# A change to a kernel

A Trainium2 kernel in raw Bass. Each change is traced through the code before it is run; then its result is given, and at the end why.

## The inputs

From the reference program:

~~~python
kernel_name = 'mk_recurrent_d2_jaxref_r8_63f2a5'
~~~

The reference program's inputs, by name, type and shape:

~~~text
L0_attn_x: float32 [2, 1024, 512]
L0_attn_Wq: float32 [512, 16, 32]
L0_attn_bq: float32 [16, 32]
L0_attn_Wk: float32 [512, 16, 8]
L0_attn_bk: float32 [16, 8]
L0_attn_Wv: float32 [512, 16, 8]
L0_attn_bv: float32 [16, 8]
L0_ffn_gate_w: float32 [513, 3]
L0_ffn_gate_b: float32 [3]
L0_ffn_w1: float32 [3, 512, 512]
L0_ffn_b1: float32 [3, 512]
L0_ffn_w2: float32 [3, 512, 512]
L0_ffn_b2: float32 [3, 512]
L1_attn_Wq: float32 [512, 512]
L1_attn_Wk: float32 [128, 512]
L1_attn_Wv: float32 [128, 512]
L1_attn_Wo: float32 [512, 512]
L1_ffn_qweight_gu: uint32 [64, 2752]
L1_ffn_qzeros_gu: uint32 [4, 344]
L1_ffn_scales_gu: float32 [4, 2752]
L1_ffn_g_idx_gu: int32 [512]
L1_ffn_qweight_down: uint32 [172, 512]
L1_ffn_qzeros_down: uint32 [10, 64]
L1_ffn_scales_down: float32 [10, 512]
L1_ffn_g_idx_down: int32 [1376]
~~~

## The kernel

This version passes the check below. Parts that the changes do not touch are left out, as marked.

~~~python
from contextlib import ExitStack
import concourse.bass as bass
from concourse import mybir
F32 = mybir.dt.float32
F32R = mybir.dt.float32r
U32 = mybir.dt.uint32
I32 = mybir.dt.int32
ALU = mybir.AluOpType
ACT = mybir.ActivationFunctionType
AX = mybir.AxisListType
P = 128
B, T, E = 2, 1024, 512
TOKENS = B * T
TILES = TOKENS // P
CH = 512
CHUNKS = TOKENS // CH
TPC = CH // P
KT = E // P
D, H, HKV = 16, 32, 8
G = H // HKV
EXPERTS = 3
EPS = 1e-5
QKV = 3 * D * HKV + EXPERTS + 1
NB = D * HKV
# ... lines 25 to 30 stand in the diff
            return ctx.enter_context(nc.sbuf_tensor(name, shape, dt))
        def sem(name):
            return ctx.enter_context(nc.semaphore(name))
        w1h, w1l = sb("w1h", [P, EXPERTS, KT, E], F32R), sb("w1l", [P, EXPERTS, KT, E], F32R)
        w2h, w2l = sb("w2h", [P, EXPERTS, KT, E], F32R), sb("w2l", [P, EXPERTS, KT, E], F32R)
        w3h, w3l = sb("w3h", [P, KT, QKV], F32R), sb("w3l", [P, KT, QKV], F32R)
        b2p = sb("b2p", [2, EXPERTS, E], F32R)
        ones_r = sb("ones_r", [2, P], F32R)
        b1_sb = sb("b1_sb", [P, EXPERTS, KT])
        ident = sb("ident", [P, P])
        mean_var = sb("mean_var", [P, TILES, 2])
        rstd, nmr = sb("rstd", [P, TILES]), sb("nmr", [P, TILES])
        bias_row = sb("bias_row", [P, B, QKV])
        select = sb("select", [P, B, 2, EXPERTS])
# ... lines 45 to 53 stand in the diff
            b2l = sb0("b2l", [1, EXPERTS, E], F32R)
            gws = sb0("gws", [P, (E + 1) * EXPERTS])
            gbs = sb0("gbs", [P, EXPERTS])
            x0 = sb0("x0", [P, B, E])
            stats = sb0("stats", [P, TILES, 6])
            stats0 = sb0("stats0", [P, B, 6])
            mv0 = sb0("mv0", [P, B, 2])
            rstd0, nmr0 = sb0("rstd0", [P, B]), sb0("nmr0", [P, B])
            neg_half = sb0("neg_half", [P, TILES])
            veps = sb0("veps", [P, TILES + B])
            abs_sum = sb0("abs_sum", [P, TILES])
            strength = sb0("strength", [P, 2, TILES])
            weighed = sb0("weighed", [P, 2, TILES])
            ones = sb0("ones", [P, P])
# ... lines 68 to 99 stand in the diff
                pool.memset(neg_half[:, :], -0.5)
# ... lines 101 to 175 stand in the diff
                    dve.drain().then_inc(stats_done, 1)
                dve.wait_ge(consts, 2)
                dve.wait_ge(qkv_in, 80)
                dve.wait_ge(small_in, 128)
                dve.tensor_reduce(w3f[:, :, 0:NB], qst.rearrange("p k (d g) -> p k d g", g=G), AX.X, ALU.add).then_inc(q_summed, 1)
                for b in range(B):
                    dve.tensor_reduce(bias_row[:, b, 0:NB], bst[:, 0:E].rearrange("p (d g) -> p d g", g=G), AX.X, ALU.add)
                    dve.tensor_copy(bias_row[:, b, NB:3 * NB], bst[:, E:])
                dve.tensor_copy(b2p[0:1], b2st[:, :, :])
                dve.drain()
                dve.tensor_copy(w3h[:, :, :], w3f[:, :, :])
# ... lines 187 to 205 stand in the diff
                dve.drain().then_inc(weighed_done, 1)
                dve.wait_ge(strength_ready, 1)
                dve.tensor_reduce(means[:, :, :], ps[:, :, :].rearrange("p k (b t) -> p k b t", b=B), AX.X, ALU.add)
                dve.drain()
                dve.tensor_scalar(means[:, 1], means[:, 1], 1e-8, None, ALU.add)
# ... lines 211 to 239 left out
        xb = sb("xb", [P, 2, TPC, E])
        xn = sb("xn", [P, TPC, E])
        xth, xtl = sb("xth", [P, KT, CH], F32R), sb("xtl", [P, KT, CH], F32R)
        af = sb("af", [P, 2, CH])
        ah, al = sb("ah", [P, 2, CH], F32R), sb("al", [P, 2, CH], F32R)
        qkv = sb("qkv", [P, TPC, QKV])
        moe = sb("moe", [P, TPC, E])
        pa, pb = sb("pa", [P, D, D, HKV]), sb("pb", [P, D, HKV, D])
        sc, at = sb("sc", [P, D, D]), sb("at", [P, D, D])
        smax, rsum = sb("smax", [P, D]), sb("rsum", [P, D])
        so = sb("so", [P, D, HKV])
        s_sb = sb("s_sb", [P, TPC, D, HKV])
        gl, gexp = sb("gl", [P, TPC, EXPERTS]), sb("gexp", [P, TPC, EXPERTS])
        gt = sb("gt", [P, 6, TPC])
        coef, coef2 = sb("coef", [P, TPC, EXPERTS]), sb("coef2", [P, TPC, EXPERTS])
        bank = ctx.enter_context(nc.psum_tensor("bank", [P, 8, 512], F32))
        xin = [sem(f"xin{u}") for u in range(2)]
        xout = [sem(f"xout{u}") for u in range(2)]
        xn_ready, tp_ready, xth_ready, xtl_ready = sem("xn_ready"), sem("tp_ready"), sem("xth_ready"), sem("xtl_ready")
        qkv_ps, qkv_ready = sem("qkv_ps"), sem("qkv_ready")
        p1_done, redA, sc_ready, exp_done, p2_done, redB = (sem(n) for n in ("p1_done", "redA", "sc_ready", "exp_done", "p2_done", "redB"))
        gl_ready, gexp_ready = sem("gl_ready"), sem("gexp_ready")
        f1_ps, act_ready, split_ready, f2_step, f2_evac = (sem(n) for n in ("f1_ps", "act_ready", "split_ready", "f2_step", "f2_evac"))
        th_ready, th_used, x1_ready = sem("th_ready"), sem("th_used"), sem("x1_ready")
# ... lines 264 to 273 stand in the diff
            sp.sem_inc(x1_ready, 1)
            for u in range(2):
                sp.dma_start(xb[:, u], xv[:, u]).then_inc(xin[u], 16)
            def body(c, u, j):
                sp.wait_ge(x1_ready, c * TPC + 1 + TPC)
                sp.dma_start(x1v[:, bass.ds(c, 1)].rearrange("p c t e -> p (c t) e"), xb[:, u]).then_inc(xout[u], 16)
                sp.wait_ge(xout[u], j * 16 + 16)
            with sp.Fori(0, CHUNKS // 2 - 1) as j:
                for u in range(2):
                    body(j * 2 + u, u, j)
                    sp.dma_start(xb[:, u], xv[:, bass.ds(j * 2 + u + 2, 1)].rearrange("p c t e -> p (c t) e")).then_inc(xin[u], 16)
            for u in range(2):
                c = CHUNKS - 2 + u
                sp.wait_ge(x1_ready, c * TPC + 1 + TPC)
                sp.dma_start(x1v[:, c], xb[:, u]).then_inc(xout[u], 16)
# ... lines 289 to 322 stand in the diff
                    f = (ACT.Tanh, ACT.Gelu, ACT.Silu)[e]
# ... lines 324 to 344 stand in the diff
            dve.sem_inc(redB, 1)
# ... lines 346 to 351 stand in the diff
                dve.drain()
                dve.tensor_reduce(smax[:, :], sc[:, :, :], AX.X, ALU.max)
                dve.drain()
                dve.tensor_tensor(sc[:, :, :], sc[:, :, :], smax[:, :].rearrange("p (d o) -> p d o", o=1).broadcast_to([P, D, D]),
                                  ALU.subtract).then_inc(sc_ready, 1)
            def sums(c, t):
                dve.wait_ge(exp_done, c * TPC + t + 1)
                dve.tensor_reduce(rsum[:, :], at[:, :, :], AX.X, ALU.add)
                dve.drain()
                dve.reciprocal(rsum[:, :], rsum[:, :])
            def mix(c, t):
                dve.wait_ge(p2_done, c * TPC + t + 2)
                dve.tensor_reduce(so[:, :, :], pb[:, :, :, :], AX.X, ALU.add).then_inc(redB, 1)
                dve.drain()
# ... lines 366 to 383 stand in the diff
                dve.tensor_tensor(gl[:, :, :], lg, gt[:, 0].rearrange("p (t o) -> p t o", o=1).broadcast_to([P, TPC, EXPERTS]),
                                  ALU.subtract).then_inc(gl_ready, 1)
                dve.wait_ge(gexp_ready, c + 1)
                dve.tensor_reduce(gt[:, 0], gexp[:, :, :], AX.X, ALU.add)
# ... lines 388 to 397 left out
                dve.tensor_tensor(gt[:, 0], gt[:, 0], gt[:, 5], ALU.add)
                dve.drain()
                dve.reciprocal(gt[:, 1], gt[:, 0])
                dve.drain()
                dve.tensor_tensor(gt[:, 4], gt[:, 4], gt[:, 1], ALU.mult)
                dve.tensor_tensor(gt[:, 5], gt[:, 5], gt[:, 1], ALU.mult)
# ... lines 404 to 497 stand in the diff
FW = [min(P, INTER - n * P) for n in range(FT)]
STEPS = [list(range(n, min(n + 2, FT))) for n in range(0, FT, 2)]
# ... lines 500 to 509 stand in the diff
            body(b * 2 + u, u, b)
def layer1_projections(nc, Wq, Wk, Wv, ident_d, rotate_d, cos_d, sin_d, x1_d, q_scr, k_scr, xth, xtl, v_all):
    with ExitStack() as ctx:
        def sb(name, shape, dt=F32):
# ... lines 514 to 522 left out
        xb, xn = sb("xb", [P, 2, TPC, E]), sb("xn", [P, TPC, E])
        stats, mv = sb("stats", [P, TPC, 6]), sb("mv", [P, TPC, 2])
        neg_half, veps = sb("neg_half", [P, TPC]), sb("veps", [P, TPC])
        rstd, nmr = sb("rstd", [P, TPC]), sb("nmr", [P, TPC])
        qf, qc, qs = sb("qf", [P, 2, CH]), sb("qc", [P, 2, CH]), sb("qs", [P, 2, CH])
        qh, ql = sb("qh", [P, 2, CH], F32R), sb("ql", [P, 2, CH], F32R)
        bank = ctx.enter_context(nc.psum_tensor("c_bank", [P, 8, 512], F32))
        w_in, ident_in, table_in = sem("w_in"), sem("ident_in"), sem("table_in")
        xin = [sem(f"xin{u}") for u in range(2)]
        q_out = [sem(f"q_out{u}") for u in range(2)]
        w_tp, w_hi, w_lo = sem("w_tp"), sem("w_hi"), sem("w_lo")
        stats_done, stats_seen, rstd_done, xn_ready = sem("stats_done"), sem("stats_seen"), sem("rstd_done"), sem("xn_ready")
        tp_ready, xth_ready, xtl_ready = sem("tp_ready"), sem("xth_ready"), sem("xtl_ready")
# ... lines 536 to 713 left out
def layer1_ffn(nc, qw_gu, qz_gu, sc_gu, gi_gu, qw_d, qz_d, sc_d, gi_d, shift_d, lane_shift_d, row_d, s_gu_scr, z_gu_scr,
               xth, xtl, acc):
    with ExitStack() as ctx:
        def sb(name, shape, dt=F32):
# ... lines 718 to 725 left out
            def sb0(name, shape, dt=F32):
                return c0.enter_context(nc.sbuf_tensor("e_" + name, shape, dt))
            def sem0(name):
                return c0.enter_context(nc.semaphore("e_" + name))
# ... lines 730 to 801 left out
        bank = ctx.enter_context(nc.psum_tensor("d_bank", [P, 8, 512], F32))
# ... lines 803 to 805 left out
        f1_ps, silu_ready, h_ready, hh_ready, hl_ready = (sem(n) for n in ("f1_ps", "silu_ready", "h_ready", "hh_ready", "hl_ready"))
# ... lines 807 to 843 left out
            def scales(s):
                if s > 0:
                    sp.wait_ge(w_ready, 6 * s + 1)
                tiles = STEPS[s]
                f0, w = tiles[0] * P, sum(FW[n] for n in tiles)
                for scr, dst in ((s_gu_scr, sz), (z_gu_scr, zz)):
                    sp.dma_start(dst[:, s % 2, :, 0:w].bitcast(F32), scr.rearrange("r (h f) -> r h f", h=2)[:, :, f0:f0 + w]).then_inc(sz_in, 16)
# ... lines 851 to 898 left out
            def product(s, b, u, n):
                k, v, rows = tile(s, b, u, n), slot(s, u, n), FW[STEPS[s][n]]
                dve.wait_ge(silu_ready, k + 1)
                dve.tensor_tensor(hs[0:rows, v], hs[0:rows, v], bank[0:rows, 2 * v + 1], ALU.mult).then_inc(h_ready, 1)
                dve.wait_ge(hh_ready, k + 1)
                dve.tensor_tensor(hl[0:rows, v], hs[0:rows, v], hh[0:rows, v].bitcast(F32), ALU.subtract).then_inc(hl_ready, 1)
            def gather(s, b, u):
                for t in range(TPC):
                    dve.wait_ge(f2_ps, (b * 2 + u) * TPC + (s * TILES + t + 2))
                    a = flat(acc[:, bass.ds((b * 2 + u) * TPC + t, 1), :])
                    if s == 0:
                        dve.tensor_copy(a, bank[:, 4 + t]).then_inc(acc_ready, 1)
                    else:
                        dve.tensor_tensor(a, a, bank[:, 4 + t], ALU.add).then_inc(acc_ready, 1)
# ... lines 913 to 1053 left out
ITEMS = [(h, q, at, min(CH, (q + 1) * P - at)) for h in range(HG) for q in range(QB) for at in range(0, (q + 1) * P, CH)]
TURN_MAXIMA = 8
# ... lines 1056 to 1062 left out
    at = (c - TURN_MAXIMA) % NC
# ... lines 1064 to 1079 left out
def layer1_attention(nc, ident_d, mask_d, minus_d, q_scr, k_scr, v_all, ctx_sb):
    with ExitStack() as ctx:
        def sb(name, shape, dt=F32):
# ... lines 1083 to 1087 left out
        qst = sb("qst", [P, STACKS, 2, T], F32R)
# ... lines 1089 to 1096 left out
        bank = ctx.enter_context(nc.psum_tensor("f_bank", [P, 8, 512], F32))
# ... lines 1098 to 1205 left out
            def turn(n, h):
                act.wait_ge(av_done, n * NU + (QPH if h == 0 else NU) + 2)
                act.wait_ge(spare_ps, (use_of(n - 1, "turn half") if h == 0 else use_of(n, "turn the group before")) + 1)
                act.activation(ctxt[:, h], sum_bank, ACT.Copy).then_inc(ctxt_ready, 1)
# ... lines 1210 to 1322 left out
            def turn(g, h, number, v):
                n = g[0]
                pe.wait_ge(spare_free, number + 1)
                pe.wait_ge(ctxt_ready, n * HALF + h + 2)
                for b in range(QPH):
                    mm = pe.transpose(spare[v][:, b * P:b * P + P], ctxt[:, h, b * P:b * P + P], ident[:, :])
                mm.then_inc(spare_ps, 1)
# ... lines 1330 to 1349 left out
            def tail(g, number):
                weighed(g, NU - 1)
                turn(g, 1, number, number % SPARE)
# ... lines 1353 to 1360 left out
def layer1_output(nc, Wo, ident_d, x1_d, ctx_sb, acc, out):
    with ExitStack() as ctx:
        def sb(name, shape, dt=F32):
# ... lines 1364 to 1372 left out
        bank = ctx.enter_context(nc.psum_tensor("g_bank", [P, 8, 512], F32))
        w_in, x_in = sem("w_in"), sem("x_in")
# ... lines 1375 to 1381 left out
        def tiles(eng, body):
            with eng.Fori(0, TILES // 2) as j:
                for u in range(2):
                    body(j * 2 + u, u, j)
# ... lines 1386 to 1391 left out
            def body(t, u, j):
                sp.wait_ge(out_ready, t + 1)
                sp.dma_start(outv[:, bass.ds(t, 1)].rearrange("p t e -> p (t e)"),
                             x1[:, bass.ds(t, 1)].rearrange("p t e -> p (t e)")).then_inc(y_out[u], 16)
# ... lines 1396 to 1411 left out
            def body(t, u, j):
                act.wait_ge(ct_tp, t + 3)
                act.wait_ge(proj_ps, t + 1)
                act.activation(cth[:, u], k4(bank[:, u]), ACT.Copy).then_inc(cth_ready, 1)
            tiles(act, body)
        @block.vector
        def _(dve):
            for o in range(KT):
                dve.wait_ge(w_hi, o + 1)
                dve.tensor_tensor(wol[:, :, o * P:o * P + P], k4(bank[:, o % 2]), woh[:, :, o * P:o * P + P].bitcast(F32),
                                  ALU.subtract).then_inc(w_lo, 1)
            dve.sem_inc(ctl_ready, 2)
            dve.wait_ge(x_in, 16)
            def body(t, u, j):
                dve.wait_ge(cth_ready, t + 1)
                dve.tensor_tensor(ctl[:, u], k4(bank[:, u]), cth[:, u].bitcast(F32), ALU.subtract).then_inc(ctl_ready, 1)
                dve.wait_ge(proj_ps, t + 3)
                a = flat(acc[:, bass.ds(t, 1)])
                x = flat(x1[:, bass.ds(t, 1)])
                dve.scalar_tensor_tensor(out=a, in0=bank[:, 2 + u], scalar=0.5, in1=a, op0=ALU.mult, op1=ALU.mult).then_inc(read_ps, 1)
                dve.drain()
                dve.tensor_tensor(x, x, a, ALU.add).then_inc(out_ready, 1)
            dve.sem_inc(read_ps, 2)
            tiles(dve, body)
        @block.tensor
        def _(pe):
            pe.sem_inc(proj_ps, 2)
            pe.wait_ge(w_in, 32)
            for o in range(KT):
                if o >= 2:
                    pe.wait_ge(w_lo, o - 1)
                for k in range(KT):
# ... lines 1444 to 1461 stand in the diff
        layer0(nc, i["L0_attn_x"], i["L0_attn_Wq"], i["L0_attn_bq"], i["L0_attn_Wk"], i["L0_attn_bk"], i["L0_attn_Wv"],
               i["L0_attn_bv"], i["L0_ffn_gate_w"], i["L0_ffn_gate_b"], i["L0_ffn_w1"], i["L0_ffn_b1"], i["L0_ffn_w2"],
               i["L0_ffn_b2"], i["ident_d"], i["strength_d"], x1_d)
    q_scr = nc.dram_tensor("q_scr", [B * HKV * G, 3, D, T], F32).ap()
    k_scr = nc.dram_tensor("k_scr", [B * HKV, 3, D, T], F32).ap()
    s_gu_scr = nc.dram_tensor("s_gu_scr", [2 * SG, 2 * INTER], F32).ap()
    z_gu_scr = nc.dram_tensor("z_gu_scr", [SG, 2 * INTER], F32).ap()
    with nc.sbuf_tensor("acc", [P, TILES, E], F32) as acc, nc.sbuf_tensor("v_all", [P, NG, T // P, 2 * D], F32) as v_all:
        with nc.sbuf_tensor("xth1", [P, KT, TOKENS], F32R) as xth, nc.sbuf_tensor("xtl1", [P, KT, TOKENS], F32R) as xtl:
# ... lines 1471 to 1475 left out
        with nc.sbuf_tensor("ctx_sb", [P, NG, T // P, HG * D], F32) as ctx_sb:
# ... lines 1477 to 1498 left out
        first = m % D < D // 2
# ... lines 1500 to 1522 left out
~~~

## The check

Each version is built for the chip and then run in the instruction-level simulator with its race detector on. The run must end, and the outputs must be finite and agree with the reference within bounds. A version can fail by a data race, a semaphore race, a deadlock, NaN or inf, wrong values, a read of memory that it has not written, or a refusal by the build. The simulator fills memory that was never written with NaN and refuses most reads of bytes that still belong to an earlier tile.

## Change 1, to the kernel above

~~~diff
--- before.py
+++ after.py
@@ -25,6 +25,10 @@
 VISION = int(T * 0.3)
 def flat(ap):
     return ap.rearrange("p a b -> p (a b)")
+def three(pe, out, wh, wl, mh, ml, first, last):
+    pe.matmul(out, wh, ml, start=first, stop=False)
+    pe.matmul(out, wl, mh, start=False, stop=False)
+    return pe.matmul(out, wh, mh, start=False, stop=last)
 def layer0(nc, x, Wq, bq, Wk, bk, Wv, bv, gate_w, gate_b, w1, b1, w2, b2, ident_d, strength_d, x1_d):
     with ExitStack() as ctx:
         def sb(name, shape, dt=F32):
@@ -45,9 +49,10 @@
         with ExitStack() as c0:
             def sb0(name, shape, dt=F32):
                 return c0.enter_context(nc.sbuf_tensor(name, shape, dt))
+            WB = 3
             xall = sb0("xall", [P, B, TILES // B, E])
-            wst = sb0("wst", [P, 2, KT, E])
-            qst = wst[:, 1]
+            wst = sb0("wst", [P, WB, KT, E])
+            qst = wst[:, WB - 1]
             w3f = sb0("w3f", [P, KT, QKV])
             bst = sb0("bst", [P, E + 2 * NB])
             b2st = sb0("b2st", [1, EXPERTS, E])
@@ -68,32 +73,44 @@
             means = sb0("means", [P, 2, B])
             ratio = sb0("ratio", [P, B])
             logits0 = sb0("logits0", [P, B, EXPERTS])
-            prod0 = sb0("prod0", [P, E])
+            prod0 = flat(w3f[:, :, :])[:, 0:E]
             ge = sb0("ge", [P, B, 3])
             rank = sb0("rank", [P, B, EXPERTS])
             ps = c0.enter_context(nc.psum_tensor("ps0", [P, 2, TILES], F32))
             def sem0(name):
                 return c0.enter_context(nc.semaphore(name))
             x_in = [sem0(f"x_in{b}") for b in range(B)]
-            w_in = [sem0(f"w_in{u}") for u in range(2)]
+            w_in = [sem0(f"w_in{u}") for u in range(WB)]
             small_in, qkv_in, x0_in = sem0("small_in"), sem0("qkv_in"), sem0("x0_in")
             stats_done, rstd_done, abs_done = sem0("stats_done"), sem0("rstd_done"), sem0("abs_done")
             stats0_done, rstd0_done, xn0_done = sem0("stats0_done"), sem0("rstd0_done"), sem0("xn0_done")
             weighed_done, strength_ready = sem0("weighed_done"), sem0("strength_ready")
-            hi_done, lo_done, consts, q_summed, b2_split, b2_in = sem0("hi_done"), sem0("lo_done"), sem0("consts"), sem0("q_summed"), sem0("b2_split"), sem0("b2_in")
+            lo_done = [sem0(f"lo_done{u}") for u in range(WB)]
+            hi_done, consts, q_summed, b2_split, b2_in = (sem0(n) for n in ("hi_done", "consts", "q_summed", "b2_split", "b2_in"))
             block = c0.enter_context(nc.Block())
             BT = TILES // B
+            POOL_LOWS, DVE_LOWS = (0, 3), (1, 2, 4, 5)
+            def low_parts(eng, numbers):
+                for n in numbers:
+                    eng.wait_ge(hi_done, n + 1)
+                    e = n // 2
+                    eng.tensor_tensor((w1l, w2l)[n % 2][:, e], wst[:, n % WB], (w1h, w2h)[n % 2][:, e].bitcast(F32),
+                                      ALU.subtract).then_inc(lo_done[n % WB], 1)
             @block.sync
             def _(sp):
                 for b in range(B):
                     sp.dma_start(xall[:, b], x[b].rearrange("(t p) e -> p t e", p=P)).then_inc(x_in[b], 16)
                 for n in range(2 * EXPERTS):
                     w, e = (w1, w2)[n % 2], n // 2
-                    if n == 1:
+                    if n == WB - 1:
                         sp.wait_ge(q_summed, 1)
-                    if n >= 2:
-                        sp.wait_ge(lo_done, n - 1)
-                    sp.dma_start(wst[:, n % 2], w[e].rearrange("(k p) f -> p k f", p=P)).then_inc(w_in[n % 2], 16)
+                    if n >= WB:
+                        sp.wait_ge(lo_done[n % WB], n // WB)
+                    sp.dma_start(wst[:, n % WB], w[e].rearrange("(k p) f -> p k f", p=P)).then_inc(w_in[n % WB], 16)
+                    if n == WB - 1:
+                        sp.wait_ge(b2_split, 1)
+                        sp.dma_start(b2p[1:2], b2l[:, :, :]).then_inc(b2_in, 16)
+                sp.wait_ge(b2_in, 16)
             @block.gpsimd
             def _(pool):
                 pool.memset(ones[:, :], 1.0).then_inc(consts, 1)
@@ -101,75 +118,72 @@
                 pool.memset(ones_r[:, :].bitcast(F32), 1.0)
                 pool.memset(w3f[:, :, QKV - 1:QKV], 0.0).then_inc(consts, 1)
                 pool.memset(bias_row[:, :, QKV - 1:QKV], 0.0)
-                pool.dma_start(x0[:, :, :], x[:, 0:1, :].rearrange("b o e -> o b e").broadcast_to([P, B, E])).then_inc(x0_in, 16)
-                pool.dma_start(gws[:, :], gate_w.rearrange("(o a) e -> o (a e)", o=1).broadcast_to([P, (E + 1) * EXPERTS])).then_inc(small_in, 16)
-                pool.dma_start(gbs[:, :], gate_b.rearrange("(o e) -> o e", o=1).broadcast_to([P, EXPERTS])).then_inc(small_in, 16)
-                for n, v in enumerate((bq, bk, bv)):
-                    at = (0, E, E + NB, E + 2 * NB)
-                    pool.dma_start(bst[:, at[n]:at[n + 1]],
-                                   v.rearrange("(o d) h -> o (d h)", o=1).broadcast_to([P, at[n + 1] - at[n]])).then_inc(small_in, 16)
-                pool.dma_start(strength[:, :, :], strength_d).then_inc(small_in, 16)
-                pool.dma_start(b2st[:, :, :], b2.rearrange("(o e) f -> o e f", o=1)).then_inc(small_in, 16)
-                pool.dma_start(b1_sb[:, :, :], b1.rearrange("e (k p) -> p e k", p=P), allow_slow_non_contiguous=True).then_inc(small_in, 16)
-                pool.wait_ge(b2_split, 1)
-                pool.dma_start(b2p[1:2], b2l[:, :, :]).then_inc(b2_in, 16)
                 pool.drain()
-                pool.wait_ge(stats0_done, 1)
-                pool.tensor_scalar(veps[:, TILES:], mv0[:, :, 1], EPS, None, ALU.add)
-                pool.drain()
-                pool.tensor_tensor(rstd0[:, :], veps[:, TILES:], neg_half[:, 0:B], ALU.pow)
-                pool.drain()
-                pool.tensor_tensor(nmr0[:, :], mv0[:, :, 0], rstd0[:, :], ALU.mult)
-                pool.drain()
-                pool.tensor_scalar(nmr0[:, :], nmr0[:, :], -1.0, None, ALU.mult).then_inc(rstd0_done, 1)
+                def scales(ve, half, mean, var, r, m, done):
+                    pool.tensor_scalar(ve, var, EPS, None, ALU.add)
+                    pool.drain()
+                    pool.tensor_tensor(r, ve, half, ALU.pow)
+                    pool.drain()
+                    pool.tensor_tensor(m, mean, r, ALU.mult)
+                    pool.drain()
+                    pool.tensor_scalar(m, m, -1.0, None, ALU.mult).then_inc(done, 1)
                 for b in range(B):
+                    if b == 1:
+                        pool.wait_ge(stats0_done, 1)
+                        scales(veps[:, TILES:], neg_half[:, 0:B], mv0[:, :, 0], mv0[:, :, 1], rstd0[:, :], nmr0[:, :], rstd0_done)
                     tiles = slice(b * BT, b * BT + BT)
                     pool.wait_ge(stats_done, b + 1)
-                    pool.tensor_scalar(veps[:, tiles], mean_var[:, tiles, 1], EPS, None, ALU.add)
-                    pool.drain()
-                    pool.tensor_tensor(rstd[:, tiles], veps[:, tiles], neg_half[:, tiles], ALU.pow)
-                    pool.drain()
-                    pool.tensor_tensor(nmr[:, tiles], mean_var[:, tiles, 0], rstd[:, tiles], ALU.mult)
-                    pool.drain()
-                    pool.tensor_scalar(nmr[:, tiles], nmr[:, tiles], -1.0, None, ALU.mult).then_inc(rstd_done, 1)
-                pool.wait_ge(b2_in, 16)
+                    scales(veps[:, tiles], neg_half[:, tiles], mean_var[:, tiles, 0], mean_var[:, tiles, 1], rstd[:, tiles],
+                           nmr[:, tiles], rstd_done)
+                low_parts(pool, POOL_LOWS)
             @block.scalar
             def _(act):
+                act.dma_start(x0[:, :, :], x[:, 0:1, :].rearrange("b o e -> o b e").broadcast_to([P, B, E])).then_inc(x0_in, 16)
                 act.dma_start(ident[:, :], ident_d).then_inc(qkv_in, 16)
                 act.dma_start(qst, Wq.rearrange("(k p) d h -> p k (d h)", p=P)).then_inc(qkv_in, 16)
                 act.dma_start(w3f[:, :, NB:2 * NB], Wk.rearrange("(k p) d h -> p k (d h)", p=P)).then_inc(qkv_in, 16)
                 act.dma_start(w3f[:, :, 2 * NB:3 * NB], Wv.rearrange("(k p) d h -> p k (d h)", p=P)).then_inc(qkv_in, 16)
                 act.dma_start(w3f[:, :, 3 * NB:3 * NB + EXPERTS],
                               gate_w[0:E].rearrange("(k p) e -> p k e", p=P)).then_inc(qkv_in, 16)
-                act.wait_ge(x0_in, 16)
-                act.wait_ge(rstd0_done, 1)
-                for b in range(B):
-                    act.activation(x0[:, b], x0[:, b], ACT.Identity, bias=nmr0[:, b:b + 1],
-                                   scale=rstd0[:, b:b + 1]).then_inc(xn0_done, 1)
+                act.dma_start(gws[:, :], gate_w.rearrange("(o a) e -> o (a e)", o=1).broadcast_to([P, (E + 1) * EXPERTS])).then_inc(small_in, 16)
+                act.dma_start(gbs[:, :], gate_b.rearrange("(o e) -> o e", o=1).broadcast_to([P, EXPERTS])).then_inc(small_in, 16)
+                for n, v in enumerate((bq, bk, bv)):
+                    at = (0, E, E + NB, E + 2 * NB)
+                    act.dma_start(bst[:, at[n]:at[n + 1]],
+                                   v.rearrange("(o d) h -> o (d h)", o=1).broadcast_to([P, at[n + 1] - at[n]])).then_inc(small_in, 16)
+                act.dma_start(strength[:, :, :], strength_d).then_inc(small_in, 16)
+                act.dma_start(b2st[:, :, :], b2.rearrange("(o e) f -> o e f", o=1)).then_inc(small_in, 16)
+                act.dma_start(b1_sb[:, :, :], b1.rearrange("e (k p) -> p e k", p=P), allow_slow_non_contiguous=True).then_inc(small_in, 16)
                 for n in range(2 * EXPERTS):
-                    act.wait_ge(w_in[n % 2], 16 * (n // 2 + 1))
-                    act.activation((w1h, w2h)[n % 2][:, n // 2], wst[:, n % 2], ACT.Copy).then_inc(hi_done, 1)
-                    if n in (1, 3):
-                        b = n // 2
-                        act.wait_ge(rstd_done, b + 1)
+                    if n < B:
+                        act.wait_ge(rstd_done, n + 1)
                         with act.Fori(0, BT) as t:
-                            tile = flat(xall[:, b, bass.ds(t, 1), :])
+                            tile = flat(xall[:, n, bass.ds(t, 1), :])
                             act.activation(tile, tile, ACT.Abs,
-                                           bias=nmr[:, bass.ds(t + b * BT, 1)], scale=rstd[:, bass.ds(t + b * BT, 1)],
-                                           accum_out=abs_sum[:, bass.ds(t + b * BT, 1)]).then_inc(abs_done, 1)
+                                           bias=nmr[:, bass.ds(t + n * BT, 1)], scale=rstd[:, bass.ds(t + n * BT, 1)],
+                                           accum_out=abs_sum[:, bass.ds(t + n * BT, 1)]).then_inc(abs_done, 1)
+                    act.wait_ge(w_in[n % WB], 16 * (n // WB + 1))
+                    act.activation((w1h, w2h)[n % 2][:, n // 2], wst[:, n % WB], ACT.Copy).then_inc(hi_done, 1)
+                    if n == 1:
+                        act.wait_ge(x0_in, 16)
+                        act.wait_ge(rstd0_done, 1)
+                        for b in range(B):
+                            act.activation(x0[:, b], x0[:, b], ACT.Identity, bias=nmr0[:, b:b + 1],
+                                           scale=rstd0[:, b:b + 1]).then_inc(xn0_done, 1)
             @block.vector
             def _(dve):
-                dve.wait_ge(x0_in, 16)
                 for b in range(B):
-                    dve.bn_stats(stats0[:, b], x0[:, b])
-                dve.drain()
-                for b in range(B):
-                    dve.bn_aggr(mv0[:, b], stats0[:, b])
-                dve.drain().then_inc(stats0_done, 1)
-                for b in range(B):
+                    if b == 1:
+                        dve.wait_ge(x0_in, 16)
+                        for bb in range(B):
+                            dve.bn_stats(stats0[:, bb], x0[:, bb])
+                        dve.drain()
+                        for bb in range(B):
+                            dve.bn_aggr(mv0[:, bb], stats0[:, bb])
+                        dve.drain().then_inc(stats0_done, 1)
                     dve.wait_ge(x_in[b], 16)
-                    with dve.Fori(0, BT) as t:
-                        dve.bn_stats(stats[:, bass.ds(t + b * BT, 1), :], flat(xall[:, b, bass.ds(t, 1), :]))
+                    for t in range(b * BT, b * BT + BT):
+                        dve.bn_stats(stats[:, t], xall[:, b, t - b * BT])
                     dve.drain()
                     for t in range(b * BT, b * BT + BT):
                         dve.bn_aggr(mean_var[:, t], stats[:, t])
@@ -187,19 +201,15 @@
                 dve.tensor_tensor(b2l[:, :, :], b2st[:, :, :], b2p[0:1].bitcast(F32), ALU.subtract).then_inc(b2_split, 1)
                 dve.drain()
                 dve.tensor_tensor(w3l[:, :, :], w3f[:, :, :], w3h[:, :, :].bitcast(F32), ALU.subtract)
-                for n in range(2 * EXPERTS):
-                    dve.wait_ge(hi_done, n + 1)
-                    e = n // 2
-                    dve.tensor_tensor((w1l, w2l)[n % 2][:, e], wst[:, n % 2], (w1h, w2h)[n % 2][:, e].bitcast(F32),
-                                      ALU.subtract).then_inc(lo_done, 1)
+                low_parts(dve, DVE_LOWS[:2])
                 dve.wait_ge(xn0_done, B)
                 gview = gws[:, 0:E * EXPERTS].rearrange("p (a e) -> p e a", e=EXPERTS)
                 for b in range(B):
                     for e in range(EXPERTS):
-                        dve.tensor_tensor(prod0[:, :], x0[:, b], gview[:, e], ALU.mult)
+                        dve.tensor_tensor_reduce(prod0, x0[:, b], gview[:, e], 1.0, 0.0, ALU.mult, ALU.add,
+                                                 logits0[:, b, e:e + 1])
                         dve.drain()
-                        dve.tensor_reduce(logits0[:, b, e:e + 1], prod0[:, :], AX.X, ALU.add)
-                        dve.drain()
+                low_parts(dve, DVE_LOWS[2:])
                 dve.wait_ge(abs_done, TILES)
                 for k in range(2):
                     dve.tensor_tensor(weighed[:, k], strength[:, k], abs_sum[:, :], ALU.mult)
@@ -264,10 +274,16 @@
         NF = EXPERTS * KT
         x1v = x1_d.rearrange("(c t p) e -> p c t e", p=P, t=TPC)
         xv = x.rearrange("b (c t p) e -> p (b c) t e", p=P, t=TPC)
-        def chunks(eng, body):
-            with eng.Fori(0, CHUNKS // 2) as j:
-                for u in range(2):
-                    body(j * 2 + u, u, j)
+        def chunk(j, k):
+            return j * 2 + k, k % 2, j + k // 2
+        def chunks(eng, head, body, tail):
+            head(chunk(0, 0))
+            body(chunk(0, 0), None, chunk(0, 1))
+            with eng.Fori(0, CHUNKS // 2 - 1) as j:
+                for k in (1, 2):
+                    body(chunk(j, k), chunk(j, k - 1), chunk(j, k + 1))
+            body(chunk(0, CHUNKS - 1), chunk(0, CHUNKS - 2), None)
+            tail(chunk(0, CHUNKS - 1))
         block = ctx.enter_context(nc.Block())
         @block.sync
         def _(sp):
@@ -289,34 +305,53 @@
                 sp.wait_ge(xout[u], 16 * (CHUNKS // 2))
         @block.gpsimd
         def _(pool):
-            def body(c, u, j):
-                for t in range(TPC):
-                    pool.wait_ge(qkv_ready, c * TPC + t + 1)
-                    pool.wait_ge(redA, c * TPC + t + 1)
-                    q = qkv[:, t, 0:NB].rearrange("p (d o h) -> p d o h", o=1, h=HKV).broadcast_to([P, D, D, HKV])
-                    k = qkv[:, t, NB:2 * NB].rearrange("p (o e h) -> p o e h", o=1, h=HKV).broadcast_to([P, D, D, HKV])
-                    pool.tensor_tensor(pa[:, :, :, :], q, k, ALU.mult).then_inc(p1_done, 1)
+            def scores(now, t):
+                c = now[0]
+                pool.wait_ge(qkv_ready, c * TPC + t + 1)
+                pool.wait_ge(redA, c * TPC + t + 1)
+                q = qkv[:, t, 0:NB].rearrange("p (d o h) -> p d o h", o=1, h=HKV).broadcast_to([P, D, D, HKV])
+                k = qkv[:, t, NB:2 * NB].rearrange("p (o e h) -> p o e h", o=1, h=HKV).broadcast_to([P, D, D, HKV])
+                pool.tensor_tensor(pa[:, :, :, :], q, k, ALU.mult).then_inc(p1_done, 1)
+            def body(now, before, after):
+                c = now[0]
+                scores(now, 0)
+                for t in range(TPC):
+                    if t + 1 < TPC:
+                        scores(now, t + 1)
                     pool.wait_ge(exp_done, c * TPC + t + 1)
                     pool.wait_ge(redB, c * TPC + t + 1)
                     a = at[:, :, :].rearrange("p d (o e) -> p d o e", o=1).broadcast_to([P, D, HKV, D])
                     v = qkv[:, t, 2 * NB:3 * NB].rearrange("p (o e h) -> p o h e", o=1, h=HKV).broadcast_to([P, D, HKV, D])
                     pool.tensor_tensor(pb[:, :, :, :], a, v, ALU.mult).then_inc(p2_done, 1)
-            chunks(pool, body)
+            chunks(pool, lambda now: None, body, lambda now: None)
         @block.scalar
         def _(act):
             act.sem_inc(p2_done, 1)
-            def body(c, u, j):
-                act.wait_ge(xin[u], j * 16 + 16)
-                for t in range(TPC):
+            def normalize(now, t):
+                c, u, turns = now
+                if t == 0:
+                    act.wait_ge(xin[u], turns * 16 + 16)
                     act.wait_ge(tp_ready, c * TPC + 1)
-                    act.activation(xn[:, t], xb[:, u, t], ACT.Identity, bias=nmr[:, bass.ds(c * TPC + t, 1)],
-                                   scale=rstd[:, bass.ds(c * TPC + t, 1)]).then_inc(xn_ready, 1)
+                act.activation(xn[:, t], xb[:, u, t], ACT.Identity, bias=nmr[:, bass.ds(c * TPC + t, 1)],
+                               scale=rstd[:, bass.ds(c * TPC + t, 1)]).then_inc(xn_ready, 1)
+            def high_parts(now):
+                c = now[0]
                 act.wait_ge(f1_ps, c * NF + 1)
-                act.wait_ge(qkv_ps, c * TPC + 1)
                 for t in range(TPC):
                     act.wait_ge(tp_ready, c * TPC + t + 2)
                     act.activation(xth[:, :, t * P:t * P + P], bank[:, t % 2].rearrange("p (k q) -> p k q", k=KT),
                                    ACT.Copy).then_inc(xth_ready, 1)
+            def gate_tanh(now, t):
+                c = now[0]
+                act.wait_ge(f2_evac, (c * EXPERTS + 2) * TPC + t + 2)
+                act.wait_ge(th_used, c * TPC + t + 1)
+                act.activation(bank[:, t % 2], moe[:, t], ACT.Tanh, scale=0.5).then_inc(th_ready, 1)
+            def head(now):
+                for t in range(TPC):
+                    normalize(now, t)
+                high_parts(now)
+            def body(now, before, after):
+                c = now[0]
                 act.wait_ge(gl_ready, c + 1)
                 act.activation(gexp[:, :, :], gl[:, :, :], ACT.Exp).then_inc(gexp_ready, 1)
                 for e in range(EXPERTS):
@@ -324,21 +359,24 @@
                     for n in range(KT):
                         m = e * KT + n
                         act.wait_ge(f1_ps, c * NF + m + 2)
-                        act.wait_ge(f2_step, c * NF + m)
-                        if m < 2:
-                            act.wait_ge(th_used, c * TPC + 2)
+                        act.wait_ge(f2_step, c * NF + m + 1)
                         act.activation(af[:, m % 2], bank[:, 2 + m % 2], f, bias=b1_sb[:, e, n:n + 1])
                         act.activation(ah[:, m % 2], bank[:, 2 + m % 2], f, bias=b1_sb[:, e, n:n + 1]).then_inc(act_ready, 1)
-                        if m % 3 == 0:
+                        if before is not None and m < TPC:
+                            gate_tanh(before, m)
+                        if m % 3 == 1:
                             t = m // 3
                             act.wait_ge(sc_ready, c * TPC + t + 1)
                             act.wait_ge(p2_done, c * TPC + t + 1)
                             act.activation(at[:, :, :], sc[:, :, :], ACT.Exp, scale=D ** -0.5).then_inc(exp_done, 1)
-                for t in range(TPC):
-                    act.wait_ge(f2_evac, c * EXPERTS * TPC + 2 * TPC + t + 2)
-                    act.wait_ge(th_used, c * TPC + t + 1)
-                    act.activation(af[:, t % 2], moe[:, t], ACT.Tanh, scale=0.5).then_inc(th_ready, 1)
-            chunks(act, body)
+                        if after is not None and m >= NF - TPC:
+                            normalize(after, m - (NF - TPC))
+                if after is not None:
+                    high_parts(after)
+            def tail(now):
+                for t in range(TPC):
+                    gate_tanh(now, t)
+            chunks(act, head, body, tail)
         @block.vector
         def _(dve):
             dve.sem_inc(redA, 1)
@@ -346,6 +384,11 @@
             dve.sem_inc(f2_evac, 1)
             dve.sem_inc(th_used, 2)
             dve.sem_inc(split_ready, 1)
+            def low_part(now, t):
+                c = now[0]
+                dve.wait_ge(xth_ready, c * TPC + t + 1)
+                dve.tensor_tensor(xtl[:, :, t * P:t * P + P], bank[:, t % 2].rearrange("p (k q) -> p k q", k=KT),
+                                  xth[:, :, t * P:t * P + P].bitcast(F32), ALU.subtract).then_inc(xtl_ready, 1)
             def scores(c, t):
                 dve.wait_ge(p1_done, c * TPC + t + 1)
                 dve.tensor_reduce(sc[:, :, :], pa[:, :, :, :], AX.X, ALU.add).then_inc(redA, 1)
@@ -366,18 +409,8 @@
                 dve.scalar_tensor_tensor(out=s_sb[:, t], in0=so[:, :, :], scalar=0.5,
                                          in1=rsum[:, :].rearrange("p (d o) -> p d o", o=1).broadcast_to([P, D, HKV]),
                                          op0=ALU.mult, op1=ALU.mult)
-            def body(c, u, j):
-                dve.wait_ge(qkv_ps, c * TPC + 1)
-                dve.wait_ge(f1_ps, c * NF + 1)
-                for t in range(TPC):
-                    dve.wait_ge(xth_ready, c * TPC + t + 1)
-                    dve.tensor_tensor(xtl[:, :, t * P:t * P + P], bank[:, t % 2].rearrange("p (k q) -> p k q", k=KT),
-                                      xth[:, :, t * P:t * P + P].bitcast(F32), ALU.subtract).then_inc(xtl_ready, 1)
-                for t in range(TPC):
-                    dve.wait_ge(qkv_ps, c * TPC + t + 2)
-                    dve.tensor_tensor(qkv[:, t], bank[:, t % 2, 0:QKV], flat(bias_row[:, bass.ds(j, 1), :]),
-                                      ALU.add).then_inc(qkv_ready, 1)
-                dve.drain()
+            def gate(now):
+                c, _, b = now
                 lg = qkv[:, :, 3 * NB:3 * NB + EXPERTS]
                 dve.tensor_reduce(gt[:, 0], lg, AX.X, ALU.max)
                 dve.drain()
@@ -404,94 +437,121 @@
                 dve.drain()
                 for i, dst in enumerate((coef, coef2)):
                     val = gt[:, 4 + i].rearrange("p (t o) -> p t o", o=1).broadcast_to([P, TPC, EXPERTS])
-                    chosen = flat(select[:, bass.ds(j, 1), i, :]).rearrange("p (o e) -> p o e", o=1).broadcast_to([P, TPC, EXPERTS])
+                    chosen = flat(select[:, bass.ds(b, 1), i, :]).rearrange("p (o e) -> p o e", o=1).broadcast_to([P, TPC, EXPERTS])
                     dve.tensor_tensor(dst[:, :, :], val, chosen, ALU.mult)
                 dve.drain()
                 dve.tensor_tensor(coef[:, :, :], coef[:, :, :], coef2[:, :, :], ALU.add)
-                scores(c, 0)
+                dve.drain()
+            def gather(c, e):
+                for t in range(TPC):
+                    dve.wait_ge(f2_step, c * NF + (e + 1) * KT + 3)
+                    if e == 0:
+                        dve.tensor_scalar(moe[:, t], bank[:, 4 + t], coef[:, t, 0:1], None, ALU.mult).then_inc(f2_evac, 1)
+                    else:
+                        dve.scalar_tensor_tensor(out=moe[:, t], in0=bank[:, 4 + t], scalar=coef[:, t, e:e + 1],
+                                                 in1=moe[:, t], op0=ALU.mult, op1=ALU.add).then_inc(f2_evac, 1)
+            def finish(now, t):
+                c, u, _ = now
+                dve.wait_ge(th_ready, c * TPC + t + 1)
+                dve.scalar_tensor_tensor(out=moe[:, t], in0=bank[:, t % 2], scalar=1.0, in1=moe[:, t],
+                                         op0=ALU.add, op1=ALU.mult).then_inc(th_used, 1)
+                dve.drain()
+                m4 = moe[:, t].rearrange("p (a g) -> p a g", g=G)
+                s4 = s_sb[:, t].rearrange("p d (h o) -> p (d h) o", o=1).broadcast_to([P, NB, G])
+                dve.tensor_tensor(m4, m4, s4, ALU.mult)
+                dve.drain()
+                dve.tensor_tensor(xb[:, u, t], xb[:, u, t], moe[:, t], ALU.add).then_inc(x1_ready, 1)
+            def head(now):
+                for t in range(TPC):
+                    low_part(now, t)
+            def body(now, before, after):
+                c, u, b = now
+                for t in range(TPC):
+                    dve.wait_ge(qkv_ps, c * TPC + t + 2)
+                    dve.tensor_tensor(qkv[:, t], bank[:, t % 2, 0:QKV], flat(bias_row[:, bass.ds(b, 1), :]),
+                                      ALU.add).then_inc(qkv_ready, 1)
+                dve.drain()
+                gate(now)
                 for m in range(NF):
-                    e = m // KT
+                    e, t = m // KT, m // 3
                     dve.wait_ge(act_ready, c * NF + m + 1)
                     dve.tensor_tensor(al[:, m % 2], af[:, m % 2], ah[:, m % 2].bitcast(F32), ALU.subtract).then_inc(split_ready, 1)
-                    t = m // 3
-                    if m % 3 == 0:
-                        sums(c, t)
-                    if m % 3 == 1:
-                        mix(c, t)
-                    if m % 3 == 2 and t < TPC - 1:
-                        scores(c, t + 1)
-                    if (m % KT == 1 and e > 0) or m == NF - 1:
-                        ee = e - 1 if m < NF - 1 else e
-                        for t in range(TPC):
-                            dve.wait_ge(f2_step, c * NF + (ee + 1) * KT + 2)
-                            if ee == 0:
-                                dve.tensor_scalar(moe[:, t], bank[:, 4 + t], coef[:, t, 0:1], None, ALU.mult).then_inc(f2_evac, 1)
-                            else:
-                                dve.scalar_tensor_tensor(out=moe[:, t], in0=bank[:, 4 + t], scalar=coef[:, t, ee:ee + 1],
-                                                         in1=moe[:, t], op0=ALU.mult, op1=ALU.add).then_inc(f2_evac, 1)
-                for t in range(TPC):
-                    dve.wait_ge(th_ready, c * TPC + t + 1)
-                    dve.scalar_tensor_tensor(out=moe[:, t], in0=af[:, t % 2], scalar=1.0, in1=moe[:, t],
-                                             op0=ALU.add, op1=ALU.mult).then_inc(th_used, 1)
-                    dve.drain()
-                    m4 = moe[:, t].rearrange("p (a g) -> p a g", g=G)
-                    s4 = s_sb[:, t].rearrange("p d (h o) -> p (d h) o", o=1).broadcast_to([P, NB, G])
-                    dve.tensor_tensor(m4, m4, s4, ALU.mult)
-                    dve.drain()
-                    dve.tensor_tensor(xb[:, u, t], xb[:, u, t], moe[:, t], ALU.add).then_inc(x1_ready, 1)
-            chunks(dve, body)
+                    if m % KT == 0 and e > 0:
+                        gather(c, e - 1)
+                    if m < TPC and before is not None:
+                        finish(before, m)
+                    if m == NF - 1 and after is not None:
+                        low_part(after, 0)
+                        low_part(after, 1)
+                    (scores, sums, mix)[m % 3](c, t)
+                if after is not None:
+                    low_part(after, 2)
+                    low_part(after, 3)
+                gather(c, EXPERTS - 1)
+            def tail(now):
+                for t in range(TPC):
+                    finish(now, t)
+            chunks(dve, head, body, tail)
         @block.tensor
         def _(pe):
             pe.sem_inc(tp_ready, 1)
             pe.sem_inc(qkv_ps, 1)
             pe.sem_inc(f1_ps, 1)
-            pe.sem_inc(f2_step, 2)
-            def three(out, wh, wl, mh, ml, first, last):
-                pe.matmul(out, wh, ml, start=first, stop=False)
-                pe.matmul(out, wl, mh, start=False, stop=False)
-                return pe.matmul(out, wh, mh, start=False, stop=last)
-            def second_product(c, m):
-                e, n = m // KT, m % KT
-                pe.wait_ge(split_ready, c * NF + m + 2)
-                if n == 0:
-                    pe.wait_ge(f2_evac, (c * EXPERTS + e) * TPC + 1)
-                for t in range(TPC):
-                    out = bank[:, 4 + t]
-                    if n == 0:
-                        pe.matmul(out, ones_r[:, :], b2p[:, e], start=True, stop=False)
-                    mm = three(out, ah[:, m % 2, t * P:t * P + P], al[:, m % 2, t * P:t * P + P], w2h[:, e, n], w2l[:, e, n],
-                               False, n == KT - 1)
-                mm.then_inc(f2_step, 1)
-            def body(c, u, j):
-                pe.wait_ge(split_ready, c * NF + 1)
-                for t in range(TPC):
+            pe.sem_inc(f2_step, 3)
+            def turn(now, tiles):
+                c = now[0]
+                for t in tiles:
                     pe.wait_ge(xn_ready, c * TPC + t + 1)
                     if t >= 2:
                         pe.wait_ge(xtl_ready, c * TPC + t - 1)
                     for k in range(KT):
                         mm = pe.transpose(bank[:, t % 2, k * P:k * P + P], xn[:, t, k * P:k * P + P], ident[:, :])
                     mm.then_inc(tp_ready, 1)
-                pe.wait_ge(xtl_ready, c * TPC + TPC)
-                for t in range(TPC):
+            def project(now):
+                c = now[0]
+                for t in range(TPC):
+                    if t == 0:
+                        pe.wait_ge(xtl_ready, c * TPC + TPC)
                     if t >= 2:
                         pe.wait_ge(qkv_ready, c * TPC + t - 1)
                     for k in range(KT):
-                        mm = three(bank[:, t % 2, 0:QKV], xth[:, k, t * P:t * P + P], xtl[:, k, t * P:t * P + P],
+                        mm = three(pe, bank[:, t % 2, 0:QKV], xth[:, k, t * P:t * P + P], xtl[:, k, t * P:t * P + P],
                                    w3h[:, k], w3l[:, k], k == 0, k == KT - 1)
                     mm.then_inc(qkv_ps, 1)
-                for m in range(NF + 1):
-                    if m < NF:
-                        e, n = m // KT, m % KT
-                        if m >= 2:
-                            pe.wait_ge(act_ready, c * NF + m - 1)
-                        for k in range(KT):
-                            mm = three(bank[:, 2 + m % 2], w1h[:, e, k, n * P:n * P + P], w1l[:, e, k, n * P:n * P + P],
-                                       xth[:, k], xtl[:, k], k == 0, k == KT - 1)
-                        mm.then_inc(f1_ps, 1)
+            def first_product(c, m):
+                e, n = m // KT, m % KT
+                if m >= 2:
+                    pe.wait_ge(act_ready, c * NF + m - 1)
+                for k in range(KT):
+                    mm = three(pe, bank[:, 2 + m % 2], w1h[:, e, k, n * P:n * P + P], w1l[:, e, k, n * P:n * P + P],
+                               xth[:, k], xtl[:, k], k == 0, k == KT - 1)
+                mm.then_inc(f1_ps, 1)
+            def second_product(c, m):
+                e, n = m // KT, m % KT
+                pe.wait_ge(split_ready, c * NF + m + 2)
+                if n == 0:
+                    pe.wait_ge(f2_evac, (c * EXPERTS + e) * TPC + 1)
+                for t in range(TPC):
+                    out = bank[:, 4 + t]
+                    if n == 0:
+                        pe.matmul(out, ones_r[:, :], b2p[:, e], start=True, stop=False)
+                    mm = three(pe, out, ah[:, m % 2, t * P:t * P + P], al[:, m % 2, t * P:t * P + P], w2h[:, e, n], w2l[:, e, n],
+                               False, n == KT - 1)
+                mm.then_inc(f2_step, 1)
+            def body(now, before, after):
+                c = now[0]
+                project(now)
+                for m in range(NF):
+                    first_product(c, m)
+                    if m == NF - 1 and after is not None:
+                        pe.wait_ge(th_used, c * TPC + 2)
+                        turn(after, (0, 1))
                     if m >= 1:
                         second_product(c, m - 1)
-                pe.wait_ge(qkv_ready, c * TPC + TPC)
-            chunks(pe, body)
+                if after is not None:
+                    turn(after, (2, 3))
+                second_product(c, NF - 1)
+            chunks(pe, lambda now: turn(now, range(TPC)), body, lambda now: None)
 INTER = 1376
 SG, SD = 4, 10
 FT = (INTER + P - 1) // P
@@ -500,10 +560,6 @@
 QKT = 2 * NB + E
 NG = B * HKV
 NBITS, PACK = 4, 8
-def three(pe, out, wh, wl, mh, ml, first, last):
-    pe.matmul(out, wh, ml, start=first, stop=False)
-    pe.matmul(out, wl, mh, start=False, stop=False)
-    return pe.matmul(out, wh, mh, start=False, stop=last)
 def chunk_pairs(eng, body):
     with eng.Fori(0, CHUNKS // 2) as b:
         for u in range(2):
@@ -1444,18 +1500,26 @@
                     mm = pe.transpose(bank[:, o % 2, k * P:k * P + P], wn[:, o, k * P:k * P + P], ident[:, :])
                 mm.then_inc(w_tp, 1)
             pe.wait_ge(w_lo, KT)
-            def body(t, u, j):
+            def turn(t, u):
                 pe.wait_ge(ct_ready, t + 1)
                 pe.wait_ge(ctl_ready, t + 1)
                 for k in range(KT):
                     mm = pe.transpose(bank[:, u, k * P:k * P + P], ct[:, u, k * P:k * P + P], ident[:, :])
                 mm.then_inc(ct_tp, 1)
+            def product(t, u):
                 pe.wait_ge(ctl_ready, t + 3)
                 pe.wait_ge(read_ps, t + 1)
                 for k in range(KT):
                     mm = three(pe, bank[:, 2 + u], cth[:, u, k], ctl[:, u, k], woh[:, k], wol[:, k], k == 0, k == KT - 1)
                 mm.then_inc(proj_ps, 1)
-            tiles(pe, body)
+            turn(0, 0)
+            with pe.Fori(0, TILES // 2 - 1) as j:
+                for u in range(2):
+                    turn(j * 2 + u + 1, 1 - u)
+                    product(j * 2 + u, u)
+            turn(TILES - 1, 1)
+            product(TILES - 2, 0)
+            product(TILES - 1, 1)
 def program(nc, i, out, x1=None):
     x1_d = nc.dram_tensor("x1_d", [TOKENS, E], F32).ap() if x1 is None else x1
     if x1 is None:
~~~

### Trace

1. Hunks in order.
 - `three` moves to module level and takes `pe`.
 - `wst` goes from 2 to WB = 3 slots, and `qst` becomes slot 2.
 - `prod0` becomes a view of `w3f`. `w_in` and `lo_done` become three semaphores each.
 - `low_parts` splits the low-part subtraction: Pool takes 0 and 3, DVE takes 1, 2, 4, 5.
 - SP takes the `b2p[1:2]` DMA. The small loads and `x0` move from the Pool queue to the ACT queue.
 - Pool's scale code becomes `scales`. ACT's Abs runs before the copies. DVE's `stats0` moves after batch 0.
 - `tensor_tensor_reduce` replaces multiply plus reduce.
 - `chunks` becomes head/body/tail. All five engines' main bodies are skewed, tanh goes to banks 0/1, and `f2_step` starts at 3.
 - `layer1_output` on PE is skewed by one tile.

2. Space, in bytes per partition.
 - Outer: four weight arrays 98304, w3h/w3l 12416, b2p 6144, ones_r 512, b1_sb 48, ident 512, mean_var 128, rstd/nmr 128, bias_row 3104, select 48. Sum 121344.
 - Inner: xall 32768, wst 24576, w3f 6208, bst 3072, b2st 6144, b2l 6144, gws 6156, gbs 12, x0 4096, stats 384, stats0 48, mv0/rstd0/nmr0 32, neg_half/veps/abs_sum 200, strength/weighed 256, ones 512, means/ratio/logits0/ge/rank 96. Sum 90704.
 - Total 212048. The Trainium skill gives about 208 KiB usable, so roughly 800 bytes remain. Rounding the small tensors to 32 bytes adds about 240. It fits; a separate `prod0` of 2048 would not have.

3. Does `prod0` clobber live `w3f`? Its readers are DVE's `w3h` copy and the `w3l` subtract, both earlier in the same queue. DVE is strict FIFO by the skill, and two `low_parts` instructions stand between. The DMA and memset writers were waited for through `qkv_in` 80 and `consts` 2. This is write-after-read on one in-order engine, and `w3f` has no later reader in the printed lines.

4. Weight ring.
 - n=0 and n=1 load freely; n=2 waits `q_summed`, since `qst` is slot 2.
 - n=3 waits `lo_done[0]` >= 1 (Pool's low 0). n=4 waits `lo_done[1]` >= 1 and n=5 waits `lo_done[2]` >= 1, both from DVE.
 - Each low part waits `hi_done`, so ACT's read is covered too. Each `lo_done[u]` has one incrementing engine.
 - ACT n=3 waits `w_in[0]` >= 32, that is, the second load.

5. Could setup deadlock? DVE does batch 0 stats, so Pool gives `rstd_done` 1, and ACT runs Abs 0 and copy 0. DVE then does `stats0` and batch 1. Pool does `rstd0_done`, then `rstd_done` 2. ACT does n=1, then x0. DVE reaches `q_summed` and `b2_split` needing only loads that wait for nothing on SP, and `consts` from Pool's first memsets. SP's wait on `b2_split` comes after n=2 is issued, and DVE's low 2 needs only n=2. Pool's low 0 follows its scales. No cycle.

6. Moved loads: `small_in` counts gws, gbs, three biases, strength, b2st and b1, so 8 × 16 = 128, matching the wait. They are plain copies, legal on ACT's HWDGE. `neg_half` is followed by `pool.drain()` before use. ACT's in-place x0 write waits `rstd0_done`, itself after DVE's drained `stats0_done`.

7. New operands: Pool's subtract has SBUF operands only. Its output is F32R, as DVE's is; the Trainium skill does not say that Pool differs here. The positional order of `tensor_tensor_reduce` is plausible: scale, scalar, two ops, accumulator. The next access follows a drain.

8. Chunk indices, CHUNKS = 4: the loop runs once (j=0) with k=1, 2. The bodies are 0, (1; 0, 2), (2; 1, 3), 3. Slots are 0, 1, 0, 1 and the third field 0, 0, 1, 1, which is both the load turn and the batch. Correct.

9. PE in body c: project, first products, with second m-1 after first m.
 - `ah[m % 2]` is reused when `f1_ps` shows first product m done. The skill says matmuls complete in order, and second m-2 precedes it, so the `f2_step` wait (count m-2) need not cover it alone.
 - `gather` waits c*12+(e+1)*4+3; with 3 initial that is exactly the expert's four products.
 - Bank 4 to 7 reuse waits `f2_evac` count (c*3+e)*4, all earlier gathers.

10. Banks 0/1, the riskiest sharing.
 - Tanh of the earlier chunk writes them after ACT's `gl_ready` wait, which follows DVE's four qkv evacuations and drain.
 - Tanh t waits `th_used` >= c*4+t+1; with 2 initial that is finish t-2.
 - PE's `turn(after, (0, 1))` waits `th_used` >= c*4+2, all finishes through chunk c-1.
 - At c=0 that wait passes at once. Is qkv then evacuated? `first_product(0, 11)` waited `act_ready`, downstream of `gl_ready`, so yes; this replaces the removed `qkv_ready` wait.
 - Turns 2 and 3 wait `xtl_ready`, and project waits for all four.

11. `xth`/`xtl` overwrite: `high_parts(after)` waits `f1_ps` (c+1)*12+1, all first products and therefore project. `low_part` follows `xth_ready`, so DVE's removed waits are inherited through ACT. `xn` reuse waits all previous turns.

12. End of body c for deadlock. ACT normalizes at m=8..11, PE turns 0/1, ACT high 0/1, DVE splits m=11 then low 0/1, PE turns 2/3. `second_product(c, 11)` waits only for that split. DVE does mix 3, low 2/3, then gather 2 on `f2_step`. `mix(c, 3)` needs Pool's p2, which needs ACT's exponent at m=10, which needs DVE's scores at m=9. All earlier. It proceeds.

13. Start of body c: ACT m=0 signals `act_ready` before tanh 0; DVE m=0 splits, finishes 0, then scores 0. ACT m=1 does tanh 1, then exp 0 on `sc_ready`. Tanh 2 needs finish 0. Pool's extra early `scores` waits `redA`, so `pa` is free. Progresses.

14. Does `mix` overwrite `s_sb` before `finish(before)`? Mix 0 is at m=2, after finish 0 at m=0; mix 1 is at m=5, after finish 3. `moe` is overwritten by gather 0 at m=4, after all four finishes. `coef` is rewritten after the previous final gather, with a drain added. `xb` for chunk 2 loads after chunk 0's store, which completes in body 1 m<4, before normalization at m=8.

15. `layer1_output`: turns 0, then 1..14 in the loop, then 15; products 0..13, then 14, 15. `turn(t+1)` needs ctl t-1, which needs product t-2 and turn t-1, both earlier. `product(t)` needs ctl t, which needs product t-1. The producer of `ct_ready` is in lines left out, so its wait cannot be checked.

16. No failing order was found. The riskiest new access is tanh/transposes sharing banks 0 and 1, closed by `pe.wait_ge(th_used, c * TPC + 2)` and ACT's `gl_ready` wait. Remaining doubts are the margin of roughly 800 bytes, Pool's F32R write and the unseen `ct` producer. The forecast is a pass.

Verdict before the run: it passes the check (chance of passing: 83 in 100).

### Result

The version was refused by the build.

~~~text
ValueError: only gpsimd can initiate dmas that cast (dtypes that differ, or float32r to float32r), but attempted to cast in_=AP(tensor=SBTensorHandle(name='b2l', shape=VecI64([1, 3, 512]), dtype=dt.float32r, base_partition=0, manual_sbuf_range=None, manual_base_name=None, donated_from=None), offset=0, ap=[[1536, 1], [512, 3], [1, 512]], const_val=None, runtime_checks=(), dep_tracking_offset=None) to out=AP(tensor=SBTensorHandle(name='b2p', shape=VecI64([2, 3, 512]), dtype=dt.float32r, base_partition=0, manual_sbuf_range=None, manual_base_name=None, donated_from=None), offset=1536, ap=[[1536, 1], [512, 3], [1, 512]], const_val=None, runtime_checks=(), dep_tracking_offset=None)
  line 1584, in kernel: program(nc, handles, out)
  line 1526, in program: layer0(nc, i["L0_attn_x"], i["L0_attn_Wq"], i["L0_attn_bq"], i["L0_attn_Wk"], i["L0_attn_bk"], i["L0_attn_Wv"],
  line 99, in layer0: @block.sync
  line 112, in _: sp.dma_start(b2p[1:2], b2l[:, :, :]).then_inc(b2_in, 16)
~~~

## Trying a fix

The message says that a DMA from float32r to float32r counts as a cast, which only gpsimd may initiate, and names `b2l` as source and `b2p` at offset 1536, its second row, as destination. Both are declared `F32R`. The copy used to be `pool.dma_start`; the change moved it to `sp.dma_start` and kept the types, so the build refuses it. A repair can make it a plain copy on SP. DVE's subtract has already written `b2l` as float32r before `b2_split`, so viewing both sides as F32 moves the finished bits, as `scales` does with `dst[...].bitcast(F32)`. Returning it to Pool would undo the move and put a wait into Pool's stream. The loads moved to ACT land in tensors declared F32, so none there needs mending.

~~~diff
--- before.py
+++ after.py
@@ -110,5 +110,5 @@
                     if n == WB - 1:
                         sp.wait_ge(b2_split, 1)
-                        sp.dma_start(b2p[1:2], b2l[:, :, :]).then_inc(b2_in, 16)
+                        sp.dma_start(b2p[1:2].bitcast(F32), b2l[:, :, :].bitcast(F32)).then_inc(b2_in, 16)
                 sp.wait_ge(b2_in, 16)
             @block.gpsimd
~~~

Both sides become F32 with the same 1536 elements, so SP's DMA no longer casts; addresses, counts and the waits on `b2_split` and `b2_in` stay. No space is added. The risk lies in what the refusal hid: the build stopped before the Pool subtract into float32r, the argument order of `tensor_tensor_reduce` and the skewed chunk bodies were reached. The recount of their semaphores shows no cycle, so a pass is more likely than not. Chance of passing: 77 in 100.

The patched version failed with a data race.

~~~text
RaceCondition: Single-core race (core 0)
WRITE(w3f) without proper synchronization with prior op READ(w3f) which is DVE instruction #45, but this WRITE is only synchronized with DVE instructions through #44.
Prior Instruction I-245 : DVE TensorTensor out=[dt.float32r@w3l_set:[[1552, 128], [1, 1552]]] in=[dt.float32@w3f_set:[[1552, 128], [1, 1552]], dt.float32@w3h_set:[[1552, 128], [1, 1552]]] op=AluOpType.subtract 
Current Instruction I-251 : DVE TENSOR_TENSOR_REDUCE wait:S[xn0_done]>=2 out=[dt.float32@w3f_set:[[1552, 128], [1, 512]], dt.float32@logits0_set:[[6, 128], [1, 1]]] in=[dt.float32@x0_set:[[1024, 128], [1, 512]], dt.float32@gws_set:[[1539, 128], [3, 512]], 0, 1] isa_opcode=174 verify=True op_name=TENSOR_TENSOR_REDUCE rd1_en=True subdim=0 shape=CustomDveShape.TTSS imm2=0.0 row=1 perf_max=0 stateful=False 
~~~

### A second try, on top of the first

The first fault is gone: the build accepts the F32 copy, and a race that it hid now shows. DVE instruction 45 subtracts `w3h` from all 1552 bytes-per-row-step elements of `w3f` into `w3l`. The change made `prod0` a view of `w3f`'s first 512 elements, and `tensor_tensor_reduce` writes it, ordered on DVE only through 44. The `dve.drain()` calls stand before the subtract; after it come `low_parts(dve, DVE_LOWS[:2])` and waits on other engines, none covering 45. Step 3 took queue order for enough. A repair has to complete that read before the first write to `prod0`. One drain ahead of the loop does so and keeps the shared space; a separate `prod0` would take another 2048 bytes per partition. Later writes to `prod0` already follow a drain.

~~~diff
--- before.py
+++ after.py
@@ -204,4 +204,5 @@
                 low_parts(dve, DVE_LOWS[:2])
                 dve.wait_ge(xn0_done, B)
+                dve.drain()
                 gview = gws[:, 0:E * EXPERTS].rearrange("p (a e) -> p e a", e=EXPERTS)
                 for b in range(B):
~~~

The drain finishes instruction 45 and both low parts before `tensor_tensor_reduce` writes `w3f`; inside the loop each write already has a drain behind it. It adds no space or semaphore and waits only on DVE's own earlier work, so no cycle arises. Recounting `moe`, `coef`, `so`, `rsum` and `s_sb` in the skewed bodies finds a drain between each read and its rewrite. A race in the unrun main phase, or wrong values, remains possible. Chance of passing: 80 in 100.

The patched version passed the check.

The pass confirms both patches, each with a run of its own: after the bitcasts the build went through, and the drain then ended the race. Main-phase races were sought only on the inputs run, and the version was not run on a chip. The patch cures the fault for the check. It gives up only DVE's freedom to run ahead at that point; a drain right after the `w3l` subtract would also do. "1552 bytes-per-row-step elements" is wrong: `[P, KT, QKV]` gives 4 × 388 = 1552 elements per partition. The second try's "a drain between each read and its rewrite" is too wide: ACT's tanh reads `moe` before `finish` rewrites it, and there `th_ready` gives the order. In `tail` no drain stands between the last `gather`, which reads `moe`, and `finish`; `f2_evac` and `th_ready` order the two through ACT.

## Why change 1 failed

The Trainium skill's page on DMA bandwidth and descriptors gives the first rule: a float32r source is read as float32, so a float32r destination always casts, and casting belongs to the GpSimd path. Before the change that issuing engine protected the copy.

The second rule is the check's: a write over bytes that an earlier compute instruction of the same engine reads needs that read completed by a drain or a semaphore, since queue order alone is not counted. Before the change `prod0` had memory of its own.

On a chip. The build refuses this version, so no program exists and nothing reaches a chip.

The trace in hindsight. Step 6 covered the loads moved to ACT and called them legal on its HWDGE. The one copy moved to SP got no such test. Step 1 listed it as "SP takes the `b2p[1:2]` DMA", and step 5 used it only for a deadlock question. The two F32R declarations, beside the skill's sentence on float32r sources, would have shown the refusal before the run. Step 7, which asked about F32R, looked only at Pool's subtract.

Step 3 found the right pair of accesses, `prod0` over `w3f`, but took strict FIFO and two intervening instructions for enough. The second run shows that the check objects to that order, and the patched version passes with a `dve.drain()` between them.

Step 1 says that all five engines' main bodies are skewed. SP's main body is unchanged in the diff; only Pool, ACT, DVE and PE go through the new `chunks`. Step 14 has chunk 0's store complete at m<4, but `sp.wait_ge(x1_ready, c * TPC + 1 + TPC)` lets it start only after finish 3 at m=3. The reload is ordered by SP's `xout` wait and ACT's `xin` wait, so that step's conclusion stands.

To carry over. When a DMA moves from the GpSimd queue to SP or ACT, check the dtypes of both operands: dtypes that differ, or a float32r destination, make the copy a cast, which only GpSimd may issue. Where the bits are already final and the copy is between two of the kernel's own SBUF tensors, as here, a float32r side can be viewed as float32 by a bitcast, so that both sides are float32. When a scratch tile becomes a view of another tensor, complete that tensor's last read before the first write through the view: by a drain or a semaphore wait on one engine, by a semaphore wait across engines.
